# A change to a kernel

A Trainium2 kernel in raw Bass. Each change is traced through the code before it is run; then its result is given, and at the end why.

## The inputs

From the reference program:

~~~python
kernel_name = 'mk_cond_resid_d4_seqx_r2_c4d35f'
~~~

The reference program's inputs, by name, type and shape:

~~~text
x: float32 [16, 512, 512]
cond_1024: float32 [16, 512]
L0_cond_W1: float32 [512, 512]
L0_cond_b1: float32 [512]
L0_cond_W2: float32 [512, 512]
L0_cond_b2: float32 [512]
L1_cond_Wx: float32 [512, 512]
L1_cond_Wh: float32 [512, 512]
L1_cond_b: float32 [512]
L2_cond_W_f: float32 [512, 512]
L2_cond_b_f: float32 [512]
L2_cond_W_i: float32 [512, 512]
L2_cond_b_i: float32 [512]
L2_cond_W_h: float32 [512, 512]
L2_cond_b_h: float32 [512]
L3_cond_base_layer: float32 [512, 512]
L3_cond_w1: float32 [512, 512]
L3_cond_b1: float32 [512]
L3_cond_w2: float32 [512, 8192]
L3_cond_b2: float32 [8192]
L3_cond_ln_g: float32 [512]
L3_cond_ln_b: float32 [512]
~~~

## The kernel

This version passes the check below. Parts that the changes do not touch are left out, as marked.

~~~python
from contextlib import ExitStack
import concourse.bass as bass
from concourse import mybir
P = 128
B, T, D = 16, 512, 512
C = D // P
TS = 32
NBLK = T // TS
TOK = B * TS
RANK = 8
PADB = 32
PAIR = 2 * RANK
YR = 3 * PAIR
EPS2 = 1e-8
LN_EPS = 1e-5
PIECES = 8
PW = TOK // PIECES
OCT = 8
RING = 2
SEG = TS + 1
HALF = B // 2
NT = T // P
F32, F32R, F16, I32 = mybir.dt.float32, mybir.dt.float32r, mybir.dt.float16, mybir.dt.int32
ALU, ACT, AX = mybir.AluOpType, mybir.ActivationFunctionType, mybir.AxisListType
QUOTA = 6
GM = 3 * C
CARRIED = 10
GROUPS = [("x", 0), ("x", 1), ("x", 2), ("x", 3), ("f", 0), ("i", 0), ("f", 1), ("i", 1), ("c", 0), ("f", 2), ("i", 2), ("c", 1),
          ("f", 3), ("i", 3), ("c", 2), ("c", 3)]
LAST_GROUPS = GROUPS[C:]
ACT_WORK = {1: [("x2h", 0), ("x2h", 1)], 2: [("x2h", 2), ("x2h", 3)], 3: [("x", 0), ("g", 3)], 4: [("x", 1)], 6: [("x", 2)], 8: [("x", 3)],
            10: [("f", 0)], 12: [("i", 0)], 13: [("x1h", 0)], 14: [("f", 1)], 16: [("i", 1)], 17: [("x1h", 1)], 19: [("g", 0)], 20: [("f", 2)],
            21: [("x1h", 2)], 22: [("i", 2)], 23: [("g", 1)], 25: [("x1h", 3)], 26: [("f", 3)], 28: [("i", 3)], 29: [("g", 2)]}
DVE_EARLY = {0: [("r", 3, 6)], 2: [("k", 1, 0)], 4: [("k", 1, 1)], 5: [("k", 2, 0)], 6: [("k", 2, 1)], 7: [("k", 3, 0)], 8: [("k", 3, 1)],
             14: [("r", 0, 0)], 15: [("r", 0, 3)], 16: [("r", 0, 6)], 18: [("r", 1, 0)], 19: [("r", 1, 3)], 20: [("r", 1, 6)],
             22: [("k", 0, 0)], 24: [("r", 2, 0)], 25: [("r", 2, 2)], 26: [("r", 2, 5)], 28: [("k", 0, 1)], 30: [("r", 3, 0)], 31: [("r", 3, 3)]}
DVE_LATE = {0: [("r", 3, 7)], 1: [("n", 2)], 2: [("p", 1, 0)], 3: [("n", 3)], 4: [("p", 1, 1)], 5: [("p", 2, 0)], 6: [("p", 2, 1)],
# ... lines 38 to 42 left out
X_STEP, X_QUOTA = 9, 3
UNITS = {3 + (9 * u + 4) // 5: u for u in range(4 * C)}
ACT_FIRST = {}
for _step, _item in ([(2 + m, ("x1h1", m)) for m in range(C)] + [(7 + n, ("w", n)) for n in range(C)] + [(13 + 4 * m + 1, ("x", m)) for m in range(C)]
                     + [(15 + n, ("w", C + n)) for n in range(C)] + [(21 + n, ("w", 2 * C + n)) for n in range(C)]
                     + [(28 + m, ("x1h", m)) for m in range(C)]):
    ACT_FIRST.setdefault(_step, []).append(_item)
DVE_FIRST_EARLY = {m + 1: [("x11", m)] for m in range(C)}
DVE_FIRST_LATE = {3: [("hgT",)], 15: [("x1", 0)], 18: [("x1", 1)], 21: [("x1", 2)], 24: [("x1", 3)]}
for _g in range(C - 1):
    DVE_FIRST_LATE.setdefault(5 + (9 * (C * _g + C - 1) + 4) // 5, []).append(("l", _g))
SLOTS = B * C
def build(nc, a, out):
    with ExitStack() as ctx:
        def sb(name, shape, dt=F32):
            return ctx.enter_context(nc.sbuf_tensor(name, shape, dt))
        def ps(name, shape):
            return ctx.enter_context(nc.psum_tensor(name, shape, F32))
        def sem(name):
            return ctx.enter_context(nc.semaphore(name))
        x2_d, g_d, n_d = (nc.dram_tensor(s, [B, P, C, T], F32, kind="Internal").ap() for s in ("x2_d", "g_d", "n_d"))
        xa_d = nc.dram_tensor("xa_d", [RANK, B, D], F32, kind="Internal").ap()
        xb_d = nc.dram_tensor("xb_d", [B, RANK, D], F32, kind="Internal").ap()
        xs_d = nc.dram_tensor("xs_d", [2, B, RANK, D], F32, kind="Internal").ap()
# ... lines 67 to 70 left out
        hbuf = sb("hbuf", [P, RING * OCT, C, B])
# ... lines 72 to 74 left out
        with ExitStack() as early:
            late1, late2 = (early.enter_context(nc.sbuf_tensor(f"late{e}", [P, C, D], F32)) for e in (1, 2))
        x1hi, x1lo = sb("x1hi", [P, C, TOK], F32R), sb("x1lo", [P, C, TOK], F32R)
        with ExitStack() as early:
            stage1, stage2 = (early.enter_context(nc.sbuf_tensor(f"stage{e}", [P, C, D], F32)) for e in (1, 2))
        x2hi, x2lo = sb("x2hi", [P, C, TOK], F32R), sb("x2lo", [P, C, TOK], F32R)
        gates = sb("gates", [P, 6, TOK])
        fbuf, ibuf, rbuf = gates[:, 0:2], gates[:, 2:4], gates[:, 4:6]
        with ExitStack() as early:
            c2s = early.enter_context(nc.sbuf_tensor("c2s", [P, C, D], F32))
        gst = sb("gst", [P, C, B, SEG])
        nst = sb("nst", [P, 2, TOK])
        with ExitStack() as early:
            row = early.enter_context(nc.sbuf_tensor("row", [1, 3, D], F32))
            cent = early.enter_context(nc.sbuf_tensor("cent", [B, D], F32))
        pout = sb("pout", [P, C, B, SEG])
        hs = sb("hs", [P, C, 2, B], F16)
        pre0, pre = sb("pre0", [P, C, B]), sb("pre", [P, C, B])
        gate2, h0wh = sb("gate2", [P, C, B]), sb("h0wh", [P, C, B])
        bias4 = sb("bias4", [P, 4, C])
        sbx, bias = bias4[:, 0, :], {k: bias4[:, n + 1, :] for n, k in enumerate("fic")}
        whs = sb("whs", [P, 4])
        warm = sb("warm", [P, 1])
        xa = sb("xa", [P, C, B, PAIR], F32R)
        xag = [sb(f"xag{q}", [P, C, YR], F32R) for q in range(2)]
        xar = sb("xar", [P, D])
        aeT, hT, hgT = (sb(s, [P, C, PADB]) for s in ("aeT", "hT", "hgT"))
# ... lines 102 to 104 left out
        recb, aux, spare, konst = ps("recb", [P, TOK]), ps("aux", [P, TOK]), ps("spare", [P, TOK]), ps("konst", [P, TOK])
        bank = [ps(f"bank{i}", [P, TOK]) for i in range(4)]
        rec = recb[:, 0:C * 2 * B].rearrange("p (c a b) -> p c a b", c=C, a=2)
        turned = recb[:, 2 * P:3 * P]
        by_batch = turned.rearrange("p (c b) -> p c b", c=C)[:, :, 0:B]
        z, z3 = aux[:, 0:P], spare[:, 0:P]
        cols = aux[:, P:P + C * B].rearrange("p (c b) -> p c b", c=C)
        xat = aux[:].rearrange("p (c r b) -> p c r b", c=C, r=RANK)
        lrp = [aux, spare]
        pz = spare[:, 0:HALF * SEG]
        w1T, w2T, w1h, wx, wh = stage1[:], chunked(xw[1]), xt[2][:], xt[3][:], gates[:, 0:C]
        raw = xt[3][:]
        ring = [flat(stage2[:]), flat(stage1[:]), flat(gates[:, 0:C])]
        lr = [rbuf[:, e, :].rearrange("p (r d) -> p r d", r=RANK) for e in range(2)]
        crow = xar[0:B, :]
        ln_rows = xa[0:B].bitcast(F32).rearrange("p c b r -> p (c b r)")
# ... lines 121 to 134 left out
        d_raw = {"f": d_f, "i": d_i, "c": d_c}
        d_ring, d_lr = [sem(f"p_d_ring{e}") for e in range(3)], [sem(f"p_d_lr{e}") for e in range(2)]
        (s_id, s_one, s_cols, s_colsT, s_z, s_zc, s_v, s_sg, s_turn, s_turned, s_ln, s_ae, s_mx, s_amx, s_wh, s_wxh, s_wxl, s_w3h, s_w3l,
         s_hyp, s_lr, s_h0) = (
            sem("p_" + s) for s in ("s_id s_one s_cols s_colsT s_z s_zc s_v s_sg s_turn s_turned s_ln s_ae s_mx s_amx s_wh s_wxh s_wxl s_w3h s_w3l "
                                    "s_hyp s_lr s_h0").split())
        (s_x1, s_x1h, s_x1l, s_xp, s_xw, s_rec, s_pre0, s_pre, s_h, s_hs, s_x2, s_x2h, s_x2l, s_lowd, s_f, s_i, s_c, s_fs, s_is, s_gs, s_r, s_fr,
         s_in, s_g, s_n, s_zero, s_car, s_P, s_X) = (
            sem("r_" + s) for s in ("s_x1 s_x1h s_x1l s_xp s_xw s_rec s_pre0 s_pre s_h s_hs s_x2 s_x2h s_x2l s_lowd s_f s_i s_c s_fs s_is s_gs s_r s_fr "
                                    "s_in s_g s_n s_zero s_car s_P s_X").split())
        d_x, d_g, d_X = ([sem(f"r_d_{s}{m}") for m in range(C)] for s in ("x", "g", "X"))
        d_n = [sem(f"r_d_n{e}") for e in range(2)]
        d_xar, d_xb, d_xs, d_base, s_xat, s_xah, s_xal, s_xbh, s_xbl, s_b2, s_bh, s_bl = (
            sem("b_" + s) for s in "d_xar d_xb d_xs d_base s_xat s_xah s_xal s_xbh s_xbl s_b2 s_bh s_bl".split())
        d_e = {k: [sem(f"t_d_e{k}{q}") for q in range(2)] for k in "gnx"}
        d_t = {k: [[sem(f"t_d_{k}{q}{h}") for h in range(2)] for q in range(2)] for k in "gnx"}
        d_xbs, d_out = [sem(f"t_d_xbs{q}") for q in range(2)], [sem(f"t_d_out{t}") for t in range(NT)]
        (s_gc, s_nc, s_xc, s_one2, s_S, s_u, s_H, s_x3, s_x3h, s_x3l, s_xag, s_pm, s_yp, s_yh, s_yl, s_op, s_o) = (
            sem("t_" + s) for s in "s_gc s_nc s_xc s_one2 s_S s_u s_H s_x3 s_x3h s_x3l s_xag s_pm s_yp s_yh s_yl s_op s_o".split())
        made = {"x": s_xp, "f": s_f, "i": s_i, "c": s_c}
        def emptied(kind):
            return {"x": s_xw, "f": s_fs, "i": s_is, "c": s_n}[kind]
        def loaded(eng, kind, k):
# ... lines 158 to 172 left out
            def load_x(q, m):
                if q:
                    sp.wait_ge(d_x[m], 16 * q)
                if q >= 4:
                    sp.wait_ge(d_X[m], 16 * (q - 3))
                sp.dma_start(xt[q % 4][:, m, :], a["x"][q, m]).then_inc(d_x[m], 16)
            def columns(dst, b, m):
                return dst[:, :, m, b * TS:(b + 1) * TS].rearrange("b p t -> p b t")
            def spill_g(b, m):
                sp.wait_ge(s_g, C * b + m + 1)
                sp.dma_start(columns(g_d, b, m), gst[:, m, :, 1:SEG]).then_inc(d_g[m], 16)
            def spill_n(b, m):
                sp.wait_ge(s_n, C * b + m + 1)
                sp.dma_start(columns(n_d, b, m), nst[:, m % 2, :].rearrange("p (b t) -> p b t", t=TS)).then_inc(d_n[m % 2], 16)
            def spill_X(b, m):
                sp.wait_ge(s_X, C * b + m + 1)
                sp.dma_start(columns(x2_d, b, m), xt[b % 4][:, m, :].rearrange("p (b t) -> p b t", t=TS)).then_inc(d_X[m], 16)
            def unit(u):
                g, k = u // C, u % C
                if u == 1:
                    sp.wait_ge(s_z, 1)
                elif u == 2:
                    sp.wait_ge(s_wh, 8)
                    sp.wait_ge(s_z, 3)
                elif u >= 3:
                    sp.wait_ge(s_hyp, u - 2)
                sp.dma_start(ring[u % 3], a["w2"][k * P:(k + 1) * P, g * C * D:(g + 1) * C * D]).then_inc(d_ring[u % 3], 16)
            def gate_weight(n):
                if n:
                    sp.wait_ge(s_w3l, C * n)
                else:
                    sp.wait_ge(s_wxl, C)
                sp.dma_start(raw, a[("Wf", "Wi", "Wc")[n]]).then_inc((d_f, d_i, d_c)[n], 16)
            def factors_out(g):
                sp.wait_ge(s_lr, g + 1)
                for e in range(C):
                    src, d0 = lr[g % 2][e * PADB:e * PADB + B], (g % 2 * C + e) * (D // RANK)
                    dst = xa_d.rearrange("r b d -> b r d") if g < 2 else xb_d
                    sp.dma_start(dst[:, :, d0:d0 + D // RANK], src).then_inc(d_lr[g % 2], 16)
# ... lines 212 to 254 left out
            def leftovers(b):
                spill_n(b, 2)
                spill_n(b, 3)
                spill_g(b, 3)
                for m in range(1, C):
                    spill_X(b, m)
                    if m > 1 and b + 4 < NBLK:
                        load_x(b + 4, m - 1)
                if b + 4 < NBLK:
                    load_x(b + 4, C - 1)
            def within(b):
                spill_g(b, 0)
                spill_n(b, 0)
                spill_g(b, 1)
                spill_n(b, 1)
                spill_X(b, 0)
                spill_g(b, 2)
                if b + 4 < NBLK:
                    load_x(b + 4, 0)
# ... lines 274 to 317 left out
            def last_g(m):
                spill_g(last, m)
                sp.dma_start(gin[1][:, m, mid:T], gst[:, m, 1, 1:SEG]).then_inc(d_e["g"][1], 16)
            def last_n(m):
                spill_n(last, m)
                sp.dma_start(nin[1][:, m, mid:T], nst[:, m % 2, TS:2 * TS]).then_inc(d_e["n"][1], 16)
            def last_X(m):
                spill_X(last, m)
                sp.dma_start(xin[1][:, m, mid:T], xt[3][:, m, TS:2 * TS]).then_inc(d_e["x"][1], 16)
# ... lines 327 to 339 left out
            def load(kind, b, h):
                q, pair = b % 2, slice(2 * h, 2 * h + 2)
                sp.wait_ge({"g": s_S, "n": s_x3, "x": s_x3l}[kind], C * (b - 2) + 2 * h + 2)
                sp.dma_start(target[kind][q][:, pair, :], source[kind][b, :, pair, :]).then_inc(d_t[kind][q][h], 16)
            def load_factor(b):
                q = b % 2
                if b >= 2:
                    sp.wait_ge(s_op, NT * (b - 1))
                else:
                    sp.wait_ge(s_c, C * NBLK)
                for n, k in enumerate((0, 0, 1, 1, 0, 0)):
                    sp.dma_start(xbs[q][n * RANK:(n + 1) * RANK].bitcast(F32), xs_d[k, b]).then_inc(d_xbs[q], 16)
            def store(b, t):
                sp.wait_ge(s_o, NT * b + t + 1)
                sp.dma_start(out[b, t * P:(t + 1) * P, :], oout[:, t, :]).then_inc(d_out[t], 16)
# ... lines 355 to 380 left out
        def _(pe):
            def step(j, t):
                pe.wait_ge(s_hs, TS * j + t + 1)
                for k in range(C):
                    for m in range(C):
                        for w in (wh_hi, wh_lo):
                            last = nc.tensor.matmul(rec[:, m].rearrange("p a b -> p (a b)"), w[:, k, m * P:(m + 1) * P],
                                                    hs[:, k].rearrange("p a b -> p (a b)"),
                                                    start=(k == 0 and m == 0 and w is wh_hi), stop=(k == C - 1),
                                                    skip_group_check=True)
                last.then_inc(s_rec, 1)
            def bank_free(j, n):
                if n >= C and (GROUPS[n - C][0] != "x" or j + 1 < NBLK):
                    kind, m = GROUPS[n - C]
                    pe.wait_ge(emptied(kind), C * (j + 1 if kind == "x" else j - 1) + m + 1)
                elif j <= 1:
                    pe.wait_ge(s_xw, C * j + n + 1)
                else:
                    kind, m = GROUPS[3 * C + n % C]
                    pe.wait_ge(emptied(kind), C * (j - 2) + m + 1)
            def group_part(n, lo, hi, j):
                kind, m = GROUPS[n]
                b = j + 1 if kind == "x" else j - 1
                if lo == 0:
                    bank_free(j, n)
                    if kind == "x":
                        pe.wait_ge(s_x1h, C * (b + 1))
                        pe.wait_ge(s_x1l, C * (b + 1))
                    else:
                        pe.wait_ge(s_x2h, C * (b + 1))
                        pe.wait_ge(s_x2l, C * (b + 1))
                        if b == 0:
                            pe.wait_ge(s_w3l, 3 * C)
                whi, wlo = split[kind]
                ahi, alo = (x1hi, x1lo) if kind == "x" else (x2hi, x2lo)
                for e in range(lo, hi):
                    k, (w, act) = e // 3, ((whi, ahi), (wlo, ahi), (whi, alo))[e % 3]
                    last = nc.tensor.matmul(bank[n % C][:], w[:, k, m * P:(m + 1) * P], act[:, k, :], start=(e == 0), stop=(e == GM - 1))
                if hi == GM:
                    last.then_inc(made[kind], 1)
            def factor_piece(u):
                g, k = u // C, u % C
                pe.wait_ge(d_ring[u % 3], 16 * (u // 3 + 1))
                if u == 0:
                    pe.wait_ge(s_turned, 4)
                if k == 0 and g >= 2:
                    pe.wait_ge(s_lr, g - 1)
                for e in range(C):
                    last = nc.tensor.matmul(lrp[g % 2][e * PADB:(e + 1) * PADB, :], hgT[:, k, :], ring[u % 3][:, e * D:(e + 1) * D],
                                            start=(k == 0), stop=(k == C - 1), tile_position=(0, e * PADB))
                last.then_inc(s_hyp, 1)
            def dense(lhs, w, n, z):
                for c in range(C):
                    for e in range(C):
                        last = nc.tensor.matmul(z[e * PADB:(e + 1) * PADB, :], lhs[:, c, :], w[:, c, e * P:(e + 1) * P],
                                                start=(c == 0), stop=(c == C - 1 and n is None), tile_position=(0, e * PADB))
                for e in range(C if n is not None else 0):
                    last = nc.tensor.matmul(z[e * PADB:(e + 1) * PADB, :], ones[:], row[:, n, e * P:(e + 1) * P],
                                            start=False, stop=True, tile_position=(0, e * PADB))
                last.then_inc(s_z, 1)
            def turn(src, dst):
                nc.tensor.transpose(dst, src[:], ident[:]).then_inc(s_turn, 1)
# ... lines 443 to 480 left out
            pe.wait_ge(s_wh, 8)
            pe.wait_ge(s_turned, 3)
            at = 0
            for t in range(TS):
# ... lines 485 to 492 left out
            for j in range(1, NBLK):
                for t in range(TS):
                    step(j, t)
                    for n, lo in ((e // GM, e % GM) for e in range(t * QUOTA, (t + 1) * QUOTA)):
                        if GROUPS[n][0] != "x" or j + 1 < NBLK:
                            group_part(n, lo, lo + 1, j)
                    if j == NBLK - 1 and t == 2:
                        pe.wait_ge(d_xar, 16)
                        for c in range(C):
                            last = nc.tensor.transpose(xat[:, c].rearrange("p r b -> p (r b)"), xar[:, c * P:(c + 1) * P], ident[:])
                        last.then_inc(s_xat, 1)
            b = NBLK - 1
            for n, (kind, m) in enumerate(LAST_GROUPS):
                before, chunk = GROUPS[3 * C + n] if n < C else LAST_GROUPS[n - C]
                pe.wait_ge(emptied(before), C * (b - 1 if n < C else b) + chunk + 1)
                whi, wlo = split[kind]
                for k in range(C):
                    if n == 0:
                        pe.wait_ge(s_x2h, C * b + k + 1)
                    for w in (whi, wlo):
                        nc.tensor.matmul(bank[n % C][:], w[:, k, m * P:(m + 1) * P], x2hi[:, k, :], start=(k == 0 and w is whi), stop=False)
                if n == 0:
                    pe.wait_ge(s_x2l, C * b + C // 2)
                    pe.wait_ge(s_lowd, C // 2)
                for k in range(C):
                    last = nc.tensor.matmul(bank[n % C][:], whi[:, k, m * P:(m + 1) * P], x2lo[:, k, :], start=False, stop=(k == C - 1))
                last.then_inc(made[kind], 1)
            def chunk_products(b, m):
# ... lines 521 to 534 left out
                for t in range(NT):
                    if m == 0 and b:
                        pe.wait_ge(s_o, NT * (b - 1) + t + 1)
                    elif m == 0:
                        kind, chunk = LAST_GROUPS[2 * C + t]
                        pe.wait_ge(emptied(kind), C * (NBLK - 1) + chunk + 1)
                    tok = slice(t * P, (t + 1) * P)
                    for e, (x3, w) in enumerate(((x3hi, bhi), (x3lo, bhi), (x3hi, blo))):
                        last = nc.tensor.matmul(bank[t][:], x3[q][:, m, tok], w[:, m, :], start=(m == 0 and e == 0), stop=False)
                last.then_inc(s_pm, 1)
            for b in range(B):
# ... lines 546 to 549 left out
                for t in range(NT):
                    nc.tensor.matmul(bank[t][:], ys[b % 2][:, t * P:(t + 1) * P], xbs[b % 2], start=False, stop=True).then_inc(s_op, 1)
        @block.scalar
        def _(act):
            unscale = act.alloc_register("unscale")
            def tanh(j, t):
                o = (TS * j + t) // OCT
                act.wait_ge(s_pre, TS * j + t + 1)
                if t % OCT == 0 and o >= RING:
                    act.wait_ge(s_x2, o - RING + 1)
                nc.scalar.activation(hs[:, :, 0, :], pre[:], ACT.Tanh, scale=unscale).then_inc(s_h, 1)
                nc.scalar.activation(hbuf[:, t % (RING * OCT)], pre[:], ACT.Tanh, scale=unscale).then_inc(s_h, 1)
            def x1_high(q, m):
                act.wait_ge(s_x1, C * q + m + 1)
                if q:
                    act.wait_ge(s_xp, C * q)
                nc.scalar.copy(x1hi[:, m, :], xt[q % 4][:, m, :]).then_inc(s_x1h, 1)
            def input_products(q, m):
                act.wait_ge(s_xp, C * q + m + 1)
                nc.scalar.activation(xw[q % 2][:, :, m, :].rearrange("p t b -> p b t"), bank[m][:].rearrange("p (b t) -> p b t", t=TS),
                                     ACT.Identity, bias=sbx[:, m:m + 1], scale=whs[:, 2:3]).then_inc(s_xw, 1)
            def x2_high(b, m):
                act.wait_ge(s_x2, C * (b + 1))
                if b:
                    act.wait_ge(s_c, C * b)
                else:
                    act.wait_ge(s_hyp, C * C)
                    act.wait_ge(s_w3l, 3 * C)
                nc.scalar.copy(x2hi[:, m, :], xt[b % 4][:, m, :]).then_inc(s_x2h, 1)
            def gate(b, kind, m, n):
                act.wait_ge(made[kind], C * b + m + 1)
                if C * b + m >= 2:
                    act.wait_ge(s_g if kind == "f" else s_n, C * b + m - 1)
                nc.scalar.activation((fbuf if kind == "f" else ibuf)[:, m % 2, :], bank[n % C][:], ACT.Sigmoid,
                                     bias=bias[kind][:, m:m + 1]).then_inc(emptied(kind), 1)
            def forget_share(b, m):
                act.wait_ge(s_fr, C * b + m + 1)
                if b:
                    act.wait_ge(d_g[m], 16 * b)
                    act.wait_ge(s_P, 2 * (C * (b - 1) + m + 1))
                else:
                    act.wait_ge(s_zero, 2)
                nc.scalar.activation(gst[:, m, :, 1:SEG], fbuf[:, m % 2, :].rearrange("p (b t) -> p b t", t=TS), ACT.Copy, bias=EPS2).then_inc(s_g, 1)
            def weight_high(n):
                act.wait_ge(d_raw["fic"[n // C]], 16)
                nc.scalar.copy(split["fic"[n // C]][0][:, n % C, :], raw[:, n % C, :]).then_inc(s_w3h, 1)
            def base_high(c):
                act.wait_ge(s_b2, c + 1)
                nc.scalar.copy(bhi[:, c, :], braw[:, c, :]).then_inc(s_bh, 1)
# ... lines 599 to 631 left out
            for j in range(1, NBLK):
                for t in range(TS):
                    tanh(j, t)
                    for kind, m in ACT_WORK.get(t, []):
                        if kind == "x1h":
                            if j + 2 < NBLK:
                                x1_high(j + 2, m)
                            elif j + 1 == NBLK:
                                base_high(m)
                        elif kind == "x":
                            if j + 1 < NBLK:
                                input_products(j + 1, m)
                            elif m == 3:
                                act.wait_ge(s_xat, 1)
                                nc.scalar.copy(xa[:, :, :, 0:RANK], xat.rearrange("p c r b -> p c b r")).then_inc(s_xah, 1)
                            elif m == 2:
                                act.wait_ge(d_xb, 16)
                                nc.scalar.copy(xbh.bitcast(F32R), xbraw).then_inc(s_xbh, 1)
                        elif kind == "x2h":
# ... lines 651 to 657 left out
            def factor_groups(b):
                if b >= 2:
                    act.wait_ge(s_yp, b - 1)
                nc.scalar.copy(xag[b % 2][:].rearrange("p c (g r) -> p c g r", r=PAIR),
                               xa[:, :, b:b + 1, :].to_broadcast([P, C, 3, PAIR])).then_inc(s_xag, 1)
            def last_g(m):
                forget_share(NBLK - 1, m)
                act.wait_ge(s_g, C * (NBLK - 1) + m + 1)
                nc.scalar.copy(gin[0][:, m, T - TS:T], gst[:, m, 0, 1:SEG]).then_inc(s_gc, 1)
            def x3_high(k):
                b, m = k // C, k % C
                act.wait_ge(s_x3, k + 1)
                if b >= 2:
                    act.wait_ge(s_pm, k - 2 * C + 1)
                else:
                    act.wait_ge((s_f, s_i)[b], C * NBLK)
                nc.scalar.copy(x3hi[b % 2][:, m, :], xin[b % 2][:, m, :]).then_inc(s_x3h, 1)
            def y_high(b):
                act.wait_ge(s_yp, b + 1)
                if b >= 2:
                    act.wait_ge(s_op, NT * (b - 1))
                else:
                    act.wait_ge(s_c, C * NBLK)
                nc.scalar.copy(ys[b % 2], yp[b % 2][0:YR, :]).then_inc(s_yh, 1)
            def put_out(b, t):
                act.wait_ge(s_op, NT * b + t + 1)
                if b:
                    act.wait_ge(d_out[t], 16 * b)
                nc.scalar.copy(oout[:, t, :], bank[t][:]).then_inc(s_o, 1)
# ... lines 687 to 717 left out
        def _(pool):
            def x1_low(q, m):
                pool.wait_ge(s_x1h, C * q + m + 1)
                nc.gpsimd.tensor_tensor(x1lo[:, m, :], xt[q % 4][:, m, :], x1hi[:, m, :].bitcast(F32), ALU.subtract).then_inc(s_x1l, 1)
            def x2_low(b, m):
                pool.wait_ge(s_x2h, C * b + m + 1)
                nc.gpsimd.tensor_tensor(x2lo[:, m, :], xt[b % 4][:, m, :], x2hi[:, m, :].bitcast(F32), ALU.subtract).then_inc(s_x2l, 1)
            def add_h(j, s):
                pool.wait_ge(s_h, 2 * (TS * j + OCT * (s + 1)))
                if s == 0:
                    pool.wait_ge(s_x1l, C * (j + 1))
                xs = xt[j % 4][:].rearrange("p c (b t) -> p c b t", t=TS)[:, :, :, s * OCT:(s + 1) * OCT]
                r = s % RING * OCT
                nc.gpsimd.tensor_tensor(xs, xs, hbuf[:, r:r + OCT].rearrange("p t c b -> p c b t"), ALU.add).then_inc(s_x2, 1)
            def shares(b, m):
                pool.wait_ge(s_r, PIECES * (C * b + m + 1))
                nc.gpsimd.tensor_tensor(ibuf[:, m % 2, :], ibuf[:, m % 2, :], rbuf[:, m % 2, :], ALU.mult).then_inc(s_in, 1)
                nc.gpsimd.tensor_tensor(fbuf[:, m % 2, :], fbuf[:, m % 2, :], rbuf[:, m % 2, :], ALU.mult).then_inc(s_fr, 1)
            def add_P(b, m):
                pool.wait_ge(s_P, 2 * (C * b + m + 1))
                pool.wait_ge(s_x2l, C * (b + 1) if b + 1 < NBLK else C * b + C // 2)
                if b + 1 == NBLK:
                    pool.wait_ge(s_lowd, C // 2)
                xs = xt[b % 4][:, m, :].rearrange("p (b t) -> p b t", t=TS)
                nc.gpsimd.tensor_tensor(xs, xs, pout[:, m, :, 1:SEG], ALU.add).then_inc(s_X, 1)
            def weight_low(n):
                k = "fic"[n // C]
                pool.wait_ge(s_w3h, n + 1)
                nc.gpsimd.tensor_tensor(split[k][1][:, n % C, :], raw[:, n % C, :], split[k][0][:, n % C, :].bitcast(F32), ALU.subtract).then_inc(s_w3l, 1)
            nc.gpsimd.memset(ident[:], 0.0).then_inc(s_id, 1)
# ... lines 748 to 777 left out
                def low(m):
                    if j + 2 < NBLK:
                        x1_low(j + 2, m)
                    elif j + 1 == NBLK:
                        pool.wait_ge(s_bh, m + 1)
                        nc.gpsimd.tensor_tensor(blo[:, m, :], braw[:, m, :], bhi[:, m, :].bitcast(F32), ALU.subtract).then_inc(s_bl, 1)
# ... lines 784 to 795 left out
            def times_n(k):
                b, m = k // C, k % C
                loaded(pool, "n", k)
                pool.wait_ge(s_S, k + 1)
                nc.gpsimd.tensor_tensor(nin[b % 2][:, m, :], nin[b % 2][:, m, :], scan[k % 4], ALU.mult).then_inc(s_u, 1)
            def x3_low(k):
                b, m = k // C, k % C
                pool.wait_ge(s_x3h, k + 1)
                nc.gpsimd.tensor_tensor(x3lo[b % 2][:, m, :], xin[b % 2][:, m, :], x3hi[b % 2][:, m, :].bitcast(F32), ALU.subtract).then_inc(s_x3l, 1)
            def last_X(m):
                add_P(last, m)
                if m == 0:
                    pool.wait_ge(d_e["x"][0], 16)
                pool.wait_ge(s_X, C * last + m + 1)
                nc.gpsimd.tensor_copy(xin[0][:, m, T - TS:T], xt[3][:, m, 0:TS]).then_inc(s_xc, 1)
# ... lines 811 to 838 left out
        def _(dve):
            def x1_gated(q, m):
                dve.wait_ge(d_x[m], 16 * (q + 1))
                xs = xt[q % 4][:, m, :].rearrange("p (b t) -> p b t", t=TS)
                nc.vector.tensor_tensor(xs, xs, gate2[:, m, :].unsqueeze(2).to_broadcast([P, B, TS]), ALU.mult).then_inc(s_x1, 1)
            def gate_sum(b, m):
                dve.wait_ge(s_fs, C * b + m + 1)
                dve.wait_ge(s_is, C * b + m + 1)
                if C * b + m >= 2:
                    dve.wait_ge(s_in, C * b + m - 1)
                    dve.wait_ge(s_fr, C * b + m - 1)
                nc.vector.scalar_tensor_tensor(rbuf[:, m % 2, :], fbuf[:, m % 2, :], EPS2, ibuf[:, m % 2, :], ALU.add, ALU.add).then_inc(s_gs, 1)
            def recip(b, m, e, n=1):
                if e == 0:
                    dve.wait_ge(s_gs, C * b + m + 1)
                piece = rbuf[:, m % 2, e * PW:(e + n) * PW]
                nc.vector.reciprocal(piece, piece).then_inc(s_r, n)
            def new_info(b, m, n):
                dve.wait_ge(s_c, C * b + m + 1)
                dve.wait_ge(s_in, C * b + m + 1)
                if 2 * b + m // 2:
                    dve.wait_ge(d_n[m % 2], 16 * (2 * b + m // 2))
                if b == NBLK - 1 and m >= 2:
                    dve.wait_ge(d_e["n"][1], 64)
                nc.vector.scalar_tensor_tensor(nst[:, m % 2, :], bank[n % C][:], bias["c"][:, m:m + 1], ibuf[:, m % 2, :],
                                               ALU.add, ALU.mult).then_inc(s_n, 1)
            def carry(b, m, h):
                part = slice(h * HALF, (h + 1) * HALF)
                if C * b + m + h:
                    dve.wait_ge(s_P, 2 * (C * b + m) + h)
                src = pout[:, m, part, TS] if b else condT[:, m, part]
                nc.vector.tensor_copy(pz.rearrange("p (b t) -> p b t", t=SEG)[:, :, 0], src).then_inc(s_car, 1)
            def decay(b, m, h):
                part = slice(h * HALF, (h + 1) * HALF)
                dve.wait_ge(s_g, C * b + m + 1)
                dve.wait_ge(s_car, 2 * (C * b + m) + h + 1)
                if b and h == 0:
                    dve.wait_ge(s_X, C * (b - 1) + m + 1)
                dst, src = (s[:, m, part, :].rearrange("p b t -> p (b t)") for s in (pout, gst))
                nc.vector.tensor_tensor_scan(dst, src, pz, 0.0, ALU.mult, ALU.add).then_inc(s_P, 1)
            def work(j, t, item):
                kind, m = item[0], item[1]
                b = j - 2 if t < CARRIED else j - 1
                if kind == "x1":
                    if j + 2 < NBLK:
                        x1_gated(j + 2, m)
                    elif j + 1 == NBLK:
                        if m == 0:
                            dve.wait_ge(d_base, 16)
                        at = slice(m * P, (m + 1) * P)
                        nc.vector.scalar_tensor_tensor(braw[:, m, at], ident[:], 2.0, braw[:, m, at], ALU.mult, ALU.add).then_inc(s_b2, 1)
                elif b >= 0:
                    if kind == "s":
                        gate_sum(b, m)
                    elif kind == "r":
                        recip(b, m, item[2])
                    elif kind == "n":
                        new_info(b, m, GROUPS.index(("c", m)))
                    elif kind == "k":
                        carry(b, m, item[2])
                    else:
                        decay(b, m, item[2])
            def factors(g):
                dve.wait_ge(s_hyp, C * (g + 1))
                dve.wait_ge(d_c2, 16)
                if g >= 2:
                    dve.wait_ge(d_lr[g % 2], 16 * C)
                nc.vector.tensor_tensor(lr[g % 2], lrp[g % 2][:].rearrange("p (d r) -> p r d", r=RANK),
                                        c2s[:, g, :].rearrange("p (d r) -> p r d", r=RANK), ALU.add).then_inc(s_lr, 1)
            def first_work(item):
                if item[0] == "x11":
                    x1_gated(1, item[1])
                elif item[0] == "x1":
                    x1_gated(2, item[1])
                elif item[0] == "l":
                    factors(item[1])
                else:
                    dve.wait_ge(s_turn, 4)
                    nc.vector.tensor_copy(hgT[:].rearrange("p c b -> p (c b)"), z).then_inc(s_turned, 1)
            nc.vector.memset(hs[:], 0.0).then_inc(s_hs, 1)
            nc.vector.memset(aeT[:], 0.0)
            nc.vector.memset(konst[:], 1.0).then_inc(s_one2, 1)
            dve.wait_ge(d_cond, 32)
            nc.vector.tensor_reduce(stat[:, 0:1], crow, axis=AX.X, op=ALU.add).then_inc(s_ln, 1)
            dve.wait_ge(s_ln, 1)
            nc.vector.scalar_tensor_tensor(cent[:], stat[:, 0:1].to_broadcast([B, D]), -1.0 / D, crow, ALU.mult, ALU.add).then_inc(s_ln, 1)
            dve.wait_ge(s_ln, 3)
            nc.vector.tensor_scalar(stat[:, 2:3], stat[:, 1:2], 1.0 / D, LN_EPS, ALU.mult, ALU.add).then_inc(s_ln, 1)
            dve.wait_ge(s_ln, 5)
            nc.vector.reciprocal(stat[:, 0:1], stat[:, 3:4]).then_inc(s_ln, 1)
# ... lines 929 to 931 left out
            dve.wait_ge(s_ln, 7)
            nc.vector.tensor_tensor(ae[:], cent[:], lnb, ALU.add).then_inc(s_ae, 1)
            dve.wait_ge(s_sg, 1)
            nc.vector.tensor_tensor(hg[:], z, sg[:], ALU.mult).then_inc(s_v, 1)
            dve.wait_ge(s_turn, 1)
            nc.vector.tensor_copy(hT[:].rearrange("p c b -> p (c b)"), turned).then_inc(s_turned, 1)
            dve.wait_ge(s_turn, 2)
            nc.vector.tensor_scalar(gate2[:], by_batch, 2.0, None, ALU.add).then_inc(s_turned, 1)
            dve.wait_ge(s_turned, 2)
            for m in range(C):
                x1_gated(0, m)
            dve.wait_ge(s_cols, 1)
            nc.vector.tensor_copy(aeT[:, :, 0:B], cols).then_inc(s_colsT, 1)
            dve.wait_ge(d_wh, 16)
            nc.vector.tensor_reduce(whs[:, 0:1], wh, axis=AX.XY, op=ALU.max, apply_absolute_value=True).then_inc(s_mx, 1)
            for m in range(2, C):
                dve.wait_ge(s_x1h, m + 1)
                nc.vector.tensor_tensor(x1lo[:, m, :], xt[0][:, m, :], x1hi[:, m, :].bitcast(F32), ALU.subtract).then_inc(s_x1l, 1)
            dve.wait_ge(s_amx, 1)
            nc.vector.tensor_scalar(whs[:, 2:3].bitcast(I32), whs[:, 1:2].bitcast(I32), 0x7F800000, None, ALU.bitwise_and).then_inc(s_wh, 1)
            dve.wait_ge(s_wh, 1)
            nc.vector.tensor_scalar(whs[:, 0:1], whs[:, 2:3], 2.0 ** -100, 2.0 ** 120, ALU.max, ALU.min).then_inc(s_wh, 1)
            dve.wait_ge(s_wh, 2)
            nc.vector.tensor_scalar(whs[:, 3:4], whs[:, 0:1], 2.0 ** -14, None, ALU.mult).then_inc(s_wh, 1)
            nc.vector.tensor_scalar(whs[:, 1:2].bitcast(I32), whs[:, 0:1].bitcast(I32), -1, 254 << 23, ALU.mult, ALU.add).then_inc(s_wh, 1)
            dve.wait_ge(s_wh, 4)
            nc.vector.tensor_scalar(whs[:, 2:3], whs[:, 1:2], 2.0 ** 14, None, ALU.mult).then_inc(s_wh, 1)
            dve.wait_ge(s_wh, 5)
            nc.vector.tensor_scalar(wh_hi, wh, whs[:, 2:3], None, ALU.mult).then_inc(s_wh, 1)
            dve.wait_ge(s_wh, 6)
            nc.vector.scalar_tensor_tensor(wh_lo, wh, whs[:, 2:3], wh_hi, ALU.mult, ALU.subtract).then_inc(s_wh, 1)
            dve.wait_ge(s_z, 3)
            nc.vector.tensor_copy(zs[:], z).then_inc(s_zc, 1)
            dve.wait_ge(d_bias, 16)
            nc.vector.tensor_scalar(sbx, sbx, whs[:, 2:3], None, ALU.mult).then_inc(s_wh, 1)
            dve.wait_ge(s_turn, 3)
            nc.vector.tensor_scalar(h0wh[:], by_batch, whs[:, 2:3], None, ALU.mult).then_inc(s_turned, 1)
            dve.wait_ge(s_xw, C)
            dve.wait_ge(s_turned, 3)
            nc.vector.tensor_tensor(xw[0][:, 0], xw[0][:, 0], h0wh[:], ALU.add).then_inc(s_h0, 1)
            dve.wait_ge(s_h0, 1)
            for j in range(NBLK):
                for t in range(TS):
                    if t == 0:
                        dve.wait_ge(s_xw, C * (j + 1))
                    dve.wait_ge(s_rec, TS * j + t + 1)
                    nc.vector.tensor_tensor(pre0[:], rec[:, :, 0, :], xw[j % 2][:, t], ALU.add).then_inc(s_pre0, 1)
                    dve.wait_ge(s_pre0, TS * j + t + 1)
                    nc.vector.tensor_tensor(pre[:], rec[:, :, 1, :], pre0[:], ALU.add).then_inc(s_pre, 1)
                    if j == 0:
                        for item in DVE_FIRST_EARLY.get(t, []):
                            first_work(item)
                    else:
                        for item in DVE_EARLY.get(t, []):
                            work(j, t, item)
                    dve.wait_ge(s_h, 2 * (TS * j + t) + 2)
                    nc.vector.tensor_tensor(hs[:, :, 1, :], hbuf[:, t % (RING * OCT)], hs[:, :, 0, :], ALU.subtract).then_inc(s_hs, 1)
                    if j == 0:
                        for item in DVE_FIRST_LATE.get(t, []):
                            first_work(item)
                    else:
                        for item in DVE_LATE.get(t, []):
                            work(j, t, item)
                    if j == 1 and t == 2:
                        factors(C - 1)
                    if j == 1 and t == 10:
                        nc.vector.memset(pz, 0.0).then_inc(s_zero, 1)
                        for e in range(2):
                            dve.wait_ge(d_lr[e], 16 * C * 2)
                        nc.vector.memset(gst[:, :, :, 0], 0.0).then_inc(s_zero, 1)
                    if j == NBLK - 1 and t == 10:
                        dve.wait_ge(s_xbh, 1)
                        nc.vector.tensor_tensor(xbl.bitcast(F32R), xbraw, xbh, ALU.subtract).then_inc(s_xbl, 1)
                    if j == NBLK - 1 and t == 11:
                        dve.wait_ge(s_xah, 1)
                        nc.vector.tensor_tensor(xa[:, :, :, RANK:PAIR], xat.rearrange("p c r b -> p c b r"),
                                                xa[:, :, :, 0:RANK].bitcast(F32), ALU.subtract).then_inc(s_xal, 1)
            def suffix(k):
                b, m = k // C, k % C
                loaded(dve, "g", k)
                if k >= 4:
                    dve.wait_ge(s_u, k - 3)
                elif k == 0:
                    dve.wait_ge(s_one2, 1)
                    dve.wait_ge(s_rec, TS * NBLK)
                nc.vector.tensor_tensor_scan(scan[k % 4][:, ::-1], gin[b % 2][:, m, ::-1], konst[:], 1.0, ALU.mult, ALU.mult).then_inc(s_S, 1)
            def hidden(k):
                b, m = k // C, k % C
                dve.wait_ge(s_u, k + 1)
                nc.vector.tensor_tensor_scan(nin[b % 2][:, m, :], konst[:], nin[b % 2][:, m, :], 0.0, ALU.mult, ALU.add).then_inc(s_H, 1)
                loaded(dve, "x", k)
                dve.wait_ge(s_H, k + 1)
                nc.vector.tensor_tensor(xin[b % 2][:, m, :], xin[b % 2][:, m, :], nin[b % 2][:, m, :], ALU.add).then_inc(s_x3, 1)
            def y_low(b):
                dve.wait_ge(s_yh, b + 1)
                nc.vector.tensor_tensor(ys[b % 2][2 * PAIR:YR], yp[b % 2][2 * PAIR:YR, :], ys[b % 2][2 * PAIR:YR].bitcast(F32), ALU.subtract).then_inc(s_yl, 1)
            def shares_of(m):
                gate_sum(last, m)
                recip(last, m, 0, PIECES)
            def info(m):
                new_info(last, m, LAST_GROUPS.index(("c", m)))
                if m == 0:
                    dve.wait_ge(d_e["n"][0], 16)
                dve.wait_ge(s_n, C * last + m + 1)
                nc.vector.tensor_copy(nin[0][:, m, T - TS:T], nst[:, m % 2, 0:TS]).then_inc(s_nc, 1)
            def decays(m):
                for h in range(2):
                    carry(last, m, h)
                    decay(last, m, h)
            last = NBLK - 1
            for m in range(C // 2, C):
                dve.wait_ge(s_x2h, C * last + m + 1)
                nc.vector.tensor_tensor(x2lo[:, m, :], xt[3][:, m, :], x2hi[:, m, :].bitcast(F32), ALU.subtract).then_inc(s_lowd, 1)
            for t in range(CARRIED):
                for item in DVE_EARLY.get(t, []) + DVE_LATE.get(t, []):
                    work(NBLK, t, item)
            shares_of(0)
# ... lines 1049 to 1076 left out
def flat(view):
    return view.rearrange("p c d -> p (c d)")
def chunked(steps):
    return steps[:].rearrange("p t c b -> p (t c b)").rearrange("p (c d) -> p c d", c=C)
def kernel(**inputs):
# ... lines 1082 to 1085 left out
    def by_rows(w):
        return w.reshape(C, P, -1).transpose(1, 0, 2)
    def by_column(v):
        return v.reshape(C, P).transpose(1, 0)
# ... lines 1090 to 1107 left out
    for name, view in laid.items():
        v = _np.ascontiguousarray(view)
        arrays[f"in_{name}"] = v
        args[name] = nc.dram_tensor(f"in_{name}", v.shape, _mybir.dt.from_np(v.dtype), kind="ExternalInput").ap()
    out = nc.dram_tensor("out_0", (B, T, D), F32, kind="ExternalOutput").ap()
# ... lines 1113 to 1116 left out
~~~

## The check

Each version is built for the chip and then run in the instruction-level simulator with its race detector on. The run must end, and the outputs must be finite and agree with the reference within bounds. A version can fail by a data race, a semaphore race, a deadlock, NaN or inf, wrong values, a read of memory that it has not written, or a refusal by the build. The simulator fills memory that was never written with NaN and refuses most reads of bytes that still belong to an earlier tile. The race detector takes semaphore waits and drains, with what follows from them, as order. Queue order serves between TensorE's matmuls and transposes, except in the row-tile case below; on another engine it does not order a compute instruction's write after an earlier compute instruction's read, whatever the distance. It also counts as data races, when nothing orders them, two engines on one PSUM bank and 32-partition quadrant, reads included; two matmuls from different row tiles of one tiling mode into one bank and quadrant; and two Pool instructions in which different Q7 cores both read or both write the same 16 partitions, the cores being counted from each operand's start partition. A wait on an engine's compute instruction covers its earlier compute instructions. Most reads of SBUF or PSUM bytes last written under another tensor's name are refused, padding included.

## Change 1, to the kernel above

~~~diff
--- before.py
+++ after.py
@@ -89,8 +89,8 @@
             cent = early.enter_context(nc.sbuf_tensor("cent", [B, D], F32))
         pout = sb("pout", [P, C, B, SEG])
         hs = sb("hs", [P, C, 2, B], F16)
-        pre0, pre = sb("pre0", [P, C, B]), sb("pre", [P, C, B])
-        gate2, h0wh = sb("gate2", [P, C, B]), sb("h0wh", [P, C, B])
+        pre0, pre = sb("pre0", [P, C, B]), [sb(f"pre{e + 1}", [P, C, B]) for e in range(2)]
+        h0wh = sb("h0wh", [P, C, B])
         bias4 = sb("bias4", [P, 4, C])
         sbx, bias = bias4[:, 0, :], {k: bias4[:, n + 1, :] for n, k in enumerate("fic")}
         whs = sb("whs", [P, 4])
@@ -111,6 +111,8 @@
         cols = aux[:, P:P + C * B].rearrange("p (c b) -> p c b", c=C)
         xat = aux[:].rearrange("p (c r b) -> p c r b", c=C, r=RANK)
         lrp = [aux, spare]
+        hps, gate2 = (konst[:, e * C * B:(e + 1) * C * B].rearrange("p (c b) -> p c b", c=C) for e in range(2))
+        fps = aux[:]
         pz = spare[:, 0:HALF * SEG]
         w1T, w2T, w1h, wx, wh = stage1[:], chunked(xw[1]), xt[2][:], xt[3][:], gates[:, 0:C]
         raw = xt[3][:]
@@ -138,9 +140,9 @@
          s_hyp, s_lr, s_h0) = (
             sem("p_" + s) for s in ("s_id s_one s_cols s_colsT s_z s_zc s_v s_sg s_turn s_turned s_ln s_ae s_mx s_amx s_wh s_wxh s_wxl s_w3h s_w3l "
                                     "s_hyp s_lr s_h0").split())
-        (s_x1, s_x1h, s_x1l, s_xp, s_xw, s_rec, s_pre0, s_pre, s_h, s_hs, s_x2, s_x2h, s_x2l, s_lowd, s_f, s_i, s_c, s_fs, s_is, s_gs, s_r, s_fr,
+        (s_x1, s_x1h, s_x1l, s_xp, s_xw, s_rec, s_pre0, s_pre, s_h, s_hb, s_hs, s_x2, s_x2h, s_x2l, s_lowd, s_f, s_i, s_c, s_fs, s_is, s_gs, s_r, s_fr,
          s_in, s_g, s_n, s_zero, s_car, s_P, s_X) = (
-            sem("r_" + s) for s in ("s_x1 s_x1h s_x1l s_xp s_xw s_rec s_pre0 s_pre s_h s_hs s_x2 s_x2h s_x2l s_lowd s_f s_i s_c s_fs s_is s_gs s_r s_fr "
+            sem("r_" + s) for s in ("s_x1 s_x1h s_x1l s_xp s_xw s_rec s_pre0 s_pre s_h s_hb s_hs s_x2 s_x2h s_x2l s_lowd s_f s_i s_c s_fs s_is s_gs s_r s_fr "
                                     "s_in s_g s_n s_zero s_car s_P s_X").split())
         d_x, d_g, d_X = ([sem(f"r_d_{s}{m}") for m in range(C)] for s in ("x", "g", "X"))
         d_n = [sem(f"r_d_n{e}") for e in range(2)]
@@ -498,6 +500,7 @@
                             group_part(n, lo, lo + 1, j)
                     if j == NBLK - 1 and t == 2:
                         pe.wait_ge(d_xar, 16)
+                        pe.wait_ge(s_gs, C * (j - 1))
                         for c in range(C):
                             last = nc.tensor.transpose(xat[:, c].rearrange("p r b -> p (r b)"), xar[:, c * P:(c + 1) * P], ident[:])
                         last.then_inc(s_xat, 1)
@@ -555,10 +558,11 @@
             def tanh(j, t):
                 o = (TS * j + t) // OCT
                 act.wait_ge(s_pre, TS * j + t + 1)
+                nc.scalar.activation(hs[:, :, 0, :], pre[t % 2][:], ACT.Tanh, scale=unscale).then_inc(s_h, 1)
+                nc.scalar.activation(hps, pre[t % 2][:], ACT.Tanh, scale=unscale).then_inc(s_h, 1)
                 if t % OCT == 0 and o >= RING:
                     act.wait_ge(s_x2, o - RING + 1)
-                nc.scalar.activation(hs[:, :, 0, :], pre[:], ACT.Tanh, scale=unscale).then_inc(s_h, 1)
-                nc.scalar.activation(hbuf[:, t % (RING * OCT)], pre[:], ACT.Tanh, scale=unscale).then_inc(s_h, 1)
+                nc.scalar.activation(hbuf[:, t % (RING * OCT)], pre[t % 2][:], ACT.Tanh, scale=unscale).then_inc(s_hb, 1)
             def x1_high(q, m):
                 act.wait_ge(s_x1, C * q + m + 1)
                 if q:
@@ -580,8 +584,14 @@
                 act.wait_ge(made[kind], C * b + m + 1)
                 if C * b + m >= 2:
                     act.wait_ge(s_g if kind == "f" else s_n, C * b + m - 1)
-                nc.scalar.activation((fbuf if kind == "f" else ibuf)[:, m % 2, :], bank[n % C][:], ACT.Sigmoid,
-                                     bias=bias[kind][:, m:m + 1]).then_inc(emptied(kind), 1)
+                if kind == "i":
+                    nc.scalar.activation(ibuf[:, m % 2, :], bank[n % C][:], ACT.Sigmoid, bias=bias["i"][:, m:m + 1]).then_inc(s_is, 1)
+                else:
+                    nc.scalar.activation(fbuf[:, m % 2, :], bank[n % C][:], ACT.Sigmoid, bias=bias["f"][:, m:m + 1])
+                    act.wait_ge(s_gs, C * b + m) if C * b + m else act.wait_ge(s_lr, C)
+                    if b == NBLK - 2 and m == 0:
+                        act.wait_ge(s_xal, 1)
+                    nc.scalar.activation(fps, bank[n % C][:], ACT.Sigmoid, bias=bias["f"][:, m:m + 1]).then_inc(s_fs, 1)
             def forget_share(b, m):
                 act.wait_ge(s_fr, C * b + m + 1)
                 if b:
@@ -641,7 +651,7 @@
                         elif kind == "x":
                             if j + 1 < NBLK:
                                 input_products(j + 1, m)
-                            elif m == 3:
+                            elif m == 0:
                                 act.wait_ge(s_xat, 1)
                                 nc.scalar.copy(xa[:, :, :, 0:RANK], xat.rearrange("p c r b -> p c b r")).then_inc(s_xah, 1)
                             elif m == 2:
@@ -723,7 +733,7 @@
                 pool.wait_ge(s_x2h, C * b + m + 1)
                 nc.gpsimd.tensor_tensor(x2lo[:, m, :], xt[b % 4][:, m, :], x2hi[:, m, :].bitcast(F32), ALU.subtract).then_inc(s_x2l, 1)
             def add_h(j, s):
-                pool.wait_ge(s_h, 2 * (TS * j + OCT * (s + 1)))
+                pool.wait_ge(s_hb, TS * j + OCT * (s + 1))
                 if s == 0:
                     pool.wait_ge(s_x1l, C * (j + 1))
                 xs = xt[j % 4][:].rearrange("p c (b t) -> p c b t", t=TS)[:, :, :, s * OCT:(s + 1) * OCT]
@@ -847,7 +857,7 @@
                 if C * b + m >= 2:
                     dve.wait_ge(s_in, C * b + m - 1)
                     dve.wait_ge(s_fr, C * b + m - 1)
-                nc.vector.scalar_tensor_tensor(rbuf[:, m % 2, :], fbuf[:, m % 2, :], EPS2, ibuf[:, m % 2, :], ALU.add, ALU.add).then_inc(s_gs, 1)
+                nc.vector.scalar_tensor_tensor(rbuf[:, m % 2, :], fps, EPS2, ibuf[:, m % 2, :], ALU.add, ALU.add).then_inc(s_gs, 1)
             def recip(b, m, e, n=1):
                 if e == 0:
                     dve.wait_ge(s_gs, C * b + m + 1)
@@ -917,7 +927,6 @@
                     nc.vector.tensor_copy(hgT[:].rearrange("p c b -> p (c b)"), z).then_inc(s_turned, 1)
             nc.vector.memset(hs[:], 0.0).then_inc(s_hs, 1)
             nc.vector.memset(aeT[:], 0.0)
-            nc.vector.memset(konst[:], 1.0).then_inc(s_one2, 1)
             dve.wait_ge(d_cond, 32)
             nc.vector.tensor_reduce(stat[:, 0:1], crow, axis=AX.X, op=ALU.add).then_inc(s_ln, 1)
             dve.wait_ge(s_ln, 1)
@@ -936,7 +945,7 @@
             dve.wait_ge(s_turn, 1)
             nc.vector.tensor_copy(hT[:].rearrange("p c b -> p (c b)"), turned).then_inc(s_turned, 1)
             dve.wait_ge(s_turn, 2)
-            nc.vector.tensor_scalar(gate2[:], by_batch, 2.0, None, ALU.add).then_inc(s_turned, 1)
+            nc.vector.tensor_scalar(gate2, by_batch, 2.0, None, ALU.add).then_inc(s_turned, 1)
             dve.wait_ge(s_turned, 2)
             for m in range(C):
                 x1_gated(0, m)
@@ -977,7 +986,7 @@
                     dve.wait_ge(s_rec, TS * j + t + 1)
                     nc.vector.tensor_tensor(pre0[:], rec[:, :, 0, :], xw[j % 2][:, t], ALU.add).then_inc(s_pre0, 1)
                     dve.wait_ge(s_pre0, TS * j + t + 1)
-                    nc.vector.tensor_tensor(pre[:], rec[:, :, 1, :], pre0[:], ALU.add).then_inc(s_pre, 1)
+                    nc.vector.tensor_tensor(pre[t % 2][:], rec[:, :, 1, :], pre0[:], ALU.add).then_inc(s_pre, 1)
                     if j == 0:
                         for item in DVE_FIRST_EARLY.get(t, []):
                             first_work(item)
@@ -985,7 +994,7 @@
                         for item in DVE_EARLY.get(t, []):
                             work(j, t, item)
                     dve.wait_ge(s_h, 2 * (TS * j + t) + 2)
-                    nc.vector.tensor_tensor(hs[:, :, 1, :], hbuf[:, t % (RING * OCT)], hs[:, :, 0, :], ALU.subtract).then_inc(s_hs, 1)
+                    nc.vector.tensor_tensor(hs[:, :, 1, :], hps, hs[:, :, 0, :], ALU.subtract).then_inc(s_hs, 1)
                     if j == 0:
                         for item in DVE_FIRST_LATE.get(t, []):
                             first_work(item)
@@ -999,10 +1008,10 @@
                         for e in range(2):
                             dve.wait_ge(d_lr[e], 16 * C * 2)
                         nc.vector.memset(gst[:, :, :, 0], 0.0).then_inc(s_zero, 1)
-                    if j == NBLK - 1 and t == 10:
+                    if j == NBLK - 1 and t == 11:
                         dve.wait_ge(s_xbh, 1)
                         nc.vector.tensor_tensor(xbl.bitcast(F32R), xbraw, xbh, ALU.subtract).then_inc(s_xbl, 1)
-                    if j == NBLK - 1 and t == 11:
+                    if j == NBLK - 1 and t == 9:
                         dve.wait_ge(s_xah, 1)
                         nc.vector.tensor_tensor(xa[:, :, :, RANK:PAIR], xat.rearrange("p c r b -> p c b r"),
                                                 xa[:, :, :, 0:RANK].bitcast(F32), ALU.subtract).then_inc(s_xal, 1)
@@ -1039,6 +1048,7 @@
                     carry(last, m, h)
                     decay(last, m, h)
             last = NBLK - 1
+            nc.vector.memset(konst[:], 1.0).then_inc(s_one2, 1)
             for m in range(C // 2, C):
                 dve.wait_ge(s_x2h, C * last + m + 1)
                 nc.vector.tensor_tensor(x2lo[:, m, :], xt[3][:, m, :], x2hi[:, m, :].bitcast(F32), ALU.subtract).then_inc(s_lowd, 1)
~~~

### Trace

1. The diff, hunk by hunk.
 - `pre` becomes two SBUF buffers, and `gate2` leaves SBUF.
 - `hps` and `gate2` become columns 0:64 and 64:128 of PSUM tensor `konst`. `fps` becomes all of `aux`.
 - Semaphore `s_hb` is added.
 - PE adds a wait on `s_gs` before the `xat` transposes.
 - `tanh` now issues three activations: `hs`, `hps`, `hbuf`. The ring wait stands before the third.
 - The f gate is computed twice, into `fbuf` and into `fps`, with waits on `s_gs`, `s_lr` and `s_xal`.
 - The `xat` copy moves from the m == 3 item to the m == 0 item. `add_h` waits on `s_hb`.
 - `gate_sum` reads `fps`. The `konst` memset moves to the end of the recurrence. `x1_gated` reads PSUM `gate2`.
 - The low half of `hs` comes from `hps`. The `xbl` and `xal` steps become t == 11 and t == 9.

2. Double-buffered `pre`. DVE writes `pre[t % 2]` at step t, and ACT reads it three times. The next write of the same buffer is at t+2. Before it, DVE passes `dve.wait_ge(s_h, 2 * (TS * j + t) + 2)` for step t+1. That covers ACT's hps activation of t+1, which follows the hbuf activation of t on ACT, and a wait on an engine's compute instruction covers its earlier compute instructions. With t=0: s_h >= 4 covers hbuf(0), and `pre[0]` is rewritten at t=2. Since TS=32 is even, the parity runs on across blocks. Closed.

3. `s_h` still rises by 2 per step, so the DVE wait of 2 at step 0 means hs and hps are both done. `s_hb` rises by 1 per step, and `add_h(0, 0)` waits for 8, which is hbuf 0..7. The ring reuse at t=16 has o=2 and waits s_x2 >= 1, directly before the hbuf write. Closed.

4. `hps` write after read. DVE reads hps(t) in the `hs[:, :, 1, :]` subtract. ACT writes hps(t+1) after `s_pre` >= t+2, an increment on a later DVE instruction, which covers the subtract. Operand count: `hps` is the one PSUM input beside SBUF `hs`, so the PSUM page's limit of one PSUM tensor input on VectorE is kept. The output of `hps` is fp32. Closed.

5. `gate2` bytes. `nc.vector.tensor_scalar(gate2, by_batch, 2.0, None, ALU.add)` writes columns 64:128 in fp32 before any `x1_gated`, after `s_turned` 2. In `x1_gated` the inputs are SBUF `xs` and PSUM `gate2`, a legal pair. The question is who else is on that bank while DVE reads it. `konst` is [P, 512] fp32, or 2 KiB: exactly one bank. `hps` and `gate2` share it on all four quadrants.

6. Which `x1_gated` calls run while hps is being written? The calls for q=0 come before the j=0 loop, and hps(0) waits for `s_pre` 1, a later DVE increment, so these are ordered. The calls in `DVE_FIRST_LATE` (steps 15, 18, 21, 24) come after the s_h wait of their step, so hps(t) is complete. hps(t+1) needs the next `pre`, which DVE issues afterwards. These are ordered too.

7. In block 0 the early list remains: `DVE_FIRST_EARLY = {m + 1: [("x11", m)] for m in range(C)}`, that is steps 1, 2, 3, 4 of block 0. Step 1 by hand:
 - DVE issues `tensor_tensor(pre[t % 2][:], ...).then_inc(s_pre, 1)`, so s_pre becomes 2.
 - DVE then runs `first_work(("x11", 0))`, hence `x1_gated(1, 0)`, reading `gate2[:, 0, :]` in the konst bank after only `d_x[0]` >= 32.
 - Only after that comes the wait s_h >= 4.
 - ACT in `tanh(0, 1)` passes `act.wait_ge(s_pre, 2)`, writes `hs`, then writes `hps` in the konst bank.

8. Does anything order that pair? ACT's wait is met by the `pre` add, which precedes the gated multiply; it says nothing of the multiply. In the other direction, DVE's wait on s_h stands behind the multiply. The helper `x1_high(1, 0)` waits on `s_x1` >= 5, but `ACT_FIRST` puts it at step 2, after hps(1). The ACT driver for block 0 is left out, but DVE needs two s_h increments per step there, and `tanh` is the printed source. An extra unseen wait between the two tanh activations is impossible, since `tanh` is printed whole. An `s_x1` wait before tanh(0,1) would contradict the step at which the table places it. The pair is unordered.

9. Does it count? Columns differ (64:80 against 0:64), but the bank and quadrants are the same. The Trainium skill's PSUM page states that a ScalarE write and a VectorE read of one bank and quadrant collide even at disjoint columns, and that the hardware does not arbitrate. The check counts this as a data race. Before the change `gate2` was SBUF, so the early position was harmless. The timing also overlaps: the multiply streams 512 elements, while hps follows one short activation.

10. `fps` on `aux`, the remaining places.
 - The first fps write, at j=1 t=10, waits `s_lr` >= 4. `factors(3)` at j=1 t=2 is the fourth, so the readers of both lrp banks are done, and `factors` had waited for the PE pieces.
 - Later fps writes wait s_gs >= 4b+m, the previous `gate_sum`. `gate_sum` waits `s_fs`, carried by the fps activation, which also covers the `fbuf` write before it. The order f0, i0, f1, i1 lets each gate_sum finish before the next f, so no cycle appears in the printed part.

11. The `xat` reuse of `aux`: at j=15, t=2, PE waits s_gs >= 56, meaning gate_sum(13, 3) has read fps. The transposes raise s_xat, ACT copies at t=3, DVE subtracts at t=9, and fps of b=14 m=0 at t=10 waits `s_xal`. ACT issues that wait after tanh(15, 10), which needs only DVE's `pre` of step 10, behind the subtract of step 9. No cycle. The `xbh` copy at ACT t=6 comes before DVE's t=11. Closed.

12. The late `konst` memset comes after DVE's last s_h wait, which covers the last hps write. `suffix` waits `s_one2` before reading it. Closed.

13. Weighing. The gate2 read against the hps write at block 0, steps 1 to 4, is unordered on every schedule and shares a bank. It comes near the start, before any other new region is used. No other fault was found, so the forecast is a data race reported as a PSUM bank conflict between VectorE and ScalarE on `konst`.

Verdict before the run: it fails with a data race (chance of passing: 4 in 100).

### Result

The version failed with a data race.

~~~text
PsumBankConflict: PSUM bank conflict (core 0): Activation WRITE(konst) and the earlier DVE READ(konst) both use PSUM bank 3, partitions 0-31, and nothing orders them: the earlier instruction is DVE instruction #36 and engine Activation is only synchronized with DVE instructions through #35.
Prior Instruction I-28446 : DVE TensorTensor wait:S[r_d_x0]>=32 out=[dt.float32@xt1_set:[[2048, 128], [1, 512]]] in=[dt.float32@xt1_set:[[2048, 128], [1, 512]], dt.float32@konst_set+64:[[512, 128], [1, 16], [0, 32]]] op=AluOpType.mult  update:S[r_s_x1]++1
Current Instruction I-23343 : ACT Activation out=[dt.float32@konst_set:[[512, 128], [1, 64]]] in=[dt.float32@pre2_set:[[64, 128], [1, 64]], 0, R[Activation_unscale], 0] func=ActivationFunctionType.Tanh  update:S[r_s_h]++1
~~~

## Trying a fix

Trace steps 7 and 8 found it. The DVE TensorTensor waiting for `r_d_x0` >= 32 is `x1_gated(1, 0)` reading `gate2` at `konst`+64; the Activation writes `hps` in that bank, 3, and is synchronized only through DVE #35, one before the read, #36. The four early reads must follow their step's `s_h` wait.

~~~diff
--- before.py
+++ after.py
@@ -988,8 +988,5 @@
                     dve.wait_ge(s_pre0, TS * j + t + 1)
                     nc.vector.tensor_tensor(pre[t % 2][:], rec[:, :, 1, :], pre0[:], ALU.add).then_inc(s_pre, 1)
-                    if j == 0:
-                        for item in DVE_FIRST_EARLY.get(t, []):
-                            first_work(item)
-                    else:
+                    if j:
                         for item in DVE_EARLY.get(t, []):
                             work(j, t, item)
@@ -997,5 +994,5 @@
                     nc.vector.tensor_tensor(hs[:, :, 1, :], hps, hs[:, :, 0, :], ALU.subtract).then_inc(s_hs, 1)
                     if j == 0:
-                        for item in DVE_FIRST_LATE.get(t, []):
+                        for item in DVE_FIRST_EARLY.get(t, []) + DVE_FIRST_LATE.get(t, []):
                             first_work(item)
                     else:
~~~

Each early multiply now follows the `s_h` wait that completes this step's `hps` write, and precedes the `pre` increment that permits the next. `x1h1` of chunk m stands at step m + 2, after the multiply at m + 1, so no cycle appears. Counts and SBUF space stay unchanged. The main risk is a hidden conflict on `aux`, where `fps` might meet left-out code of the output phase. Chance of passing: 82 in 100.

The patched version failed with a data race.

~~~text
RaceCondition: Single-core race (core 0)
WRITE(konst) without proper synchronization with prior op READ(konst) which is DVE instruction #2461, but this WRITE is only synchronized with DVE instructions through #2459.
Prior Instruction I-33354 : DVE TensorTensor wait:S[r_s_h]>=1024 out=[dt.float16@hs_set+16:[[128, 128], [32, 4], [1, 16]]] in=[dt.float32@konst_set:[[512, 128], [1, 64]], dt.float16@hs_set:[[128, 128], [32, 4], [1, 16]]] op=AluOpType.subtract  update:S[r_s_hs]++1
Current Instruction I-33357 : DVE Memset out=[dt.float32@konst_set:[[512, 128], [1, 512]]] mode=Const constant=1065353216  update:S[t_s_one2]++1
~~~

### A second try, on top of the first

The run shows that the first fault is gone and one that it hid now appears. DVE #2461 is the last subtract of the recurrence: its wait `s_h` >= 1024 is 2 * (TS * j + t) + 2 at j = 15, t = 31. It reads `hps` in `konst`. The added `nc.vector.memset(konst[:], 1.0)` after the loops overwrites it. That wait stands before the subtract and covers ACT only, and DVE queue order does not order a write after a read; DVE is known only through #2459. The old memset ran at the start, with no `hps` in the bank. A repair has to wait on the subtract's own increment. `s_hs` counts 1 for `memset(hs[:], 0.0)` and 512 subtracts, so the target is TS * NBLK + 1 = 513.

~~~diff
--- before.py
+++ after.py
@@ -1046,4 +1046,5 @@
                     decay(last, m, h)
             last = NBLK - 1
+            dve.wait_ge(s_hs, TS * NBLK + 1)
             nc.vector.memset(konst[:], 1.0).then_inc(s_one2, 1)
             for m in range(C // 2, C):
~~~

The 513th increment belongs to the subtract itself, so the wait orders the memset after it and after every earlier DVE read of `gate2`. All increments come from DVE instructions already issued, so it cannot block. `step` in PE confirms the count, since its first wait is for 1. ACT's last `hps` write is covered by `s_h` >= 1024. Left-out code that reuses `aux` after `fps` remains a risk. Chance of passing: 80 in 100.

The patched version passed the check.

The pass confirms both waits: the four multiplies stand behind `s_h`, and the `konst` memset behind `s_hs` >= 513. Two sentences of the second try are too narrow. A repair need not wait on the subtract's own increment, since an increment of a later DVE compute instruction would cover the subtract too. The `s_h` wait does not cover ACT only: ACT waited on `s_pre`, so the wait also brings in DVE's last `pre` add and what came before it, but not the subtract. The first try's argument that no cycle appears rested on ACT's left-out block 0 driver; that the runs passed this point settles it. The hunks were not each run alone after the last patch, and the patched version was not run on a chip. The patch cures both faults and keeps `hps`, `fps` and `gate2` in PSUM. It gives up the place of the `x11` multiplies in block 0, between the `pre` add and the `s_h` wait.

## Why change 1 failed

The rule for the first fault is the PSUM page's and the check's: two engines that access one bank and quadrant at the same time collide even at disjoint columns, and the check reports the pair when nothing orders it. In the earlier kernel `gate2` was in SBUF, so the early place of the multiplies was safe. By that page an actual overlap on a chip raises PSUM_COLLISION, with wrong reads or dropped writes.

The rule for the second fault is the check's: on an engine other than TensorE, queue order does not order a compute instruction's write after an earlier compute instruction's read, so the later instruction needs a drain, or a wait that follows, directly or through another engine, from an increment of the reader or of a compute instruction after it on that engine. Before the change the memset stood at the start and the subtract read `hbuf` in SBUF, so no such pair existed.

The trace in hindsight. Steps 7 and 8 decided the first fault, naming the right pair and cause.

Step 5 is false where it puts the `gate2` write "after `s_turned` 2": the code waits `s_turn` >= 2, and the write itself raises `s_turned` to 2.

Step 12 closed on "covers the last hps write" but passed over DVE's last read of `hps`, whose columns the memset overwrites. The first try's run showed this as a second fault, so step 13's "No other fault was found" did not hold either.

The pass settles steps 10 and 11 for the checker. Step 8 rested partly on ACT's left-out block 0 driver.

To carry over. When an SBUF operand moves into a PSUM bank that another engine writes every step, check that each read of it is ordered against each of those writes: after a wait for every write that precedes it, and before an increment that the next write waits for, even where the columns differ. When a write such as a memset moves to a later place, check also its own engine's last read of those bytes.
